# A change to a kernel

A Trainium2 kernel in raw Bass. Each change is traced through the code before it is run; then its result is given, and at the end why.

## The inputs

From the reference program:

~~~python
kernel_name = 'mk_vit_tower_postln_d1_tok_img768_r4_c46509'
~~~

The reference program's inputs, by name, type and shape:

~~~text
x: float32 [64, 3, 96, 96]
L0_tok_ln_gamma: float32 [3840]
L0_tok_ln_beta: float32 [3840]
L0_tok_W: float32 [192, 3840]
L0_tok_b: float32 [192]
L0_attn_Wq: float32 [192, 192]
L0_attn_bq: float32 [192]
L0_attn_Wk: float32 [192, 192]
L0_attn_bk: float32 [192]
L0_attn_Wv: float32 [192, 192]
L0_attn_bv: float32 [192]
L0_attn_rel_table: float32 [255, 192]
L0_attn_Wpk: float32 [192, 192]
L0_attn_bpk: float32 [192]
L0_attn_Wpq: float32 [192, 192]
L0_attn_bpq: float32 [192]
L0_attn_Wo: float32 [192, 192]
L0_attn_bo: float32 [192]
L0_ffn_g1: float32 [192]
L0_ffn_b1: float32 [192]
L0_ffn_g2: float32 [192]
L0_ffn_b2: float32 [192]
L0_ffn_Wr: float32 [192]
L0_ffn_br: float32 []
L0_ffn_Wq: float32 [192, 192]
L0_ffn_bq: float32 [192]
L0_ffn_Wk: float32 [192, 192]
L0_ffn_bk: float32 [192]
L0_ffn_Wv: float32 [192, 192]
L0_ffn_bv: float32 [192]
L0_ffn_Wo: float32 [192, 192]
L0_ffn_bo: float32 [192]
L0_ffn_Wm: float32 [192, 192]
L0_ffn_bm: float32 [192]
L0_ffn_W1: float32 [192, 768]
L0_ffn_bf1: float32 [768]
L0_ffn_W2: float32 [768, 192]
L0_ffn_bf2: float32 [192]
~~~

## The kernel

This version passes the check below. Parts that the changes do not touch are left out, as marked.

~~~python
from contextlib import ExitStack
import concourse.bass as bass
from concourse import mybir
F32 = mybir.dt.float32
ALU = mybir.AluOpType
ACT = mybir.ActivationFunctionType
AX = mybir.AxisListType
P = 128
B = 64
GRID = 6
T = GRID * GRID
D = 192
HALF = D // 2
# ... lines 14 to 16 left out
CH = 3
# ... lines 18 to 20 left out
NT = B * T // P
TPR = NT // GRID
TOK = B * T
CHUNK = TPR * P
# ... lines 25 to 27 left out
NQ = NB // 2 + 1
ROW = CH * NQ * B
# ... lines 30 to 32 left out
PAIRS = B // 2
NSEL = 5
SLOT = NSEL + 1
# ... lines 36 to 41 stand in the diff
        def sb(name, shape):
            return ctx.enter_context(nc.sbuf_tensor(name, shape, F32))
        def sem(name):
            return ctx.enter_context(nc.semaphore(name))
        ax = sb("arena_x", [P, NB * ROW])
        aqk = sb("arena_qk", [P, 6 * TOK + 2])
        aht = sb("arena_ht", [HALF, 2 * TOK])
        nat = sb("nat", [P, NT, D])
        ann = sb("arena_nn", [P, NT * D])
        arg = sb("arena_ring", [P, 2 * ROW + 48])
# ... lines 52 to 58 stand in the diff
        st = sb("st", [P, 128])
        ident = cs[:, 0:P]
        ident2 = cs[:, P:2 * P]
# ... lines 62 to 67 stand in the diff
            k = 2 * COLS.index(name) + m
            return colb[:, k:k + 1]
        xs = ax[:, :].rearrange("p (r c q b) -> p r c q b", r=NB, c=CH, q=NQ)
        wraw = aqk[:, 0:WRAW * D].rearrange("p (k o) -> p k o", o=D)
        o0 = WRAW * D
        wg = aqk[:, o0:o0 + WCH * (D + 1)].rearrange("p (a s c o) -> p a s c o", a=4, s=2, c=CH)
        wgf = aqk[:, o0:o0 + WCH * (D + 1)].rearrange("p (k o) -> p k o", o=D + 1)
        o0 += WCH * (D + 1)
        wgc = aqk[:, o0:o0 + 6 * D].rearrange("p (a c o) -> p a c o", a=2, c=CH)
        o0 += 6 * D
        esum = [aqk[:, o0 + 2 * k * QW:o0 + (2 * k + 1) * QW] for k in range(2)]
        usum = [aqk[:, o0 + (2 * k + 1) * QW:o0 + (2 * k + 2) * QW] for k in range(2)]
        side1 = aqk[:, o0 + 4 * QW:o0 + 5 * QW]
        assert o0 + 5 * QW <= 6 * TOK
        gams = sb("gams", [P, WRAW])
        bets = sb("bets", [P, WRAW])
        rsq = ann[:, 0:6 * QW].rearrange("p (s q) -> p s q", s=6)
        ssum = ann[:, 6 * QW:6 * QW + 2 * CHUNK].rearrange("p (s c) -> p s c", s=2)
        sq = arg[:, 0:2 * ROW].rearrange("p (s c q) -> p s c q", s=2, c=CH)
        swb = sb("swb", [P, D])
        cb = sb("cb", [P, D])
        red = sb("red", [P, 2, D])
        ones = sb("ones", [P, P])
        ht = aht[:, :].rearrange("p (m t) -> p m t", m=2)
        qt = aqk[0:HALF, 0:2 * TOK].rearrange("p (m t b) -> p m t b", m=2, t=T)
        ke = aqk[0:HALF, 2 * TOK:6 * TOK].rearrange("p (m e t b) -> p m e t b", m=2, e=2, t=T)
        cmat = ax[0:B, 0:T * HT_COLS].rearrange("p (i h j) -> p i h j", i=T, j=T)
        vz = ann[:, 4 * HT_COLS:4 * HT_COLS + 8 * D].rearrange("p (s e o) -> p s e o", s=4, e=2)
        cring = ann[:, 0:4 * HT_COLS].rearrange("p (s n c) -> p s n c", s=2, n=2)
        sring = ann[:, 4 * HT_COLS:7 * HT_COLS].rearrange("p (s c) -> p s c", s=3)
        ptr = arg[0:2 * T, 0:1200].rearrange("p (s k c) -> p s k c", s=2, k=6)
        vbd = arg[0:2 * T, 1200:1200 + 8 * D].rearrange("p (s n o) -> p s n o", s=2, n=4)
        ot = aht[:, :].rearrange("p (m t b) -> p m t b", m=2, t=T)
        relts = arg[0:HALF, 0:4 * REL].rearrange("p (v m r) -> p v m r", v=2, m=2)
        pks = arg[0:HALF, 4 * REL:8 * REL].rearrange("p (v m r) -> p v m r", v=2, m=2)
        mx = st[:, 64:100].rearrange("p (s h) -> p s h", s=3)
        rs = sb("rs", [P, 3, H])
        stats = sb("stats", [P, TPR, 6])
        mv = sb("mv", [P, TPR, 2])
        nhalf = sb("nhalf", [P, 2 * TPR])
        rst = sb("rst", [P, TPR])
        norm = ann[:, :].rearrange("p (n o) -> p n o", o=D)
        nt_ = ht
        kt = aqk[0:HALF, 2 * TOK:4 * TOK].rearrange("p (m t b) -> p m t b", m=2, t=T)
        ktf = aqk[0:HALF, 2 * TOK:4 * TOK].rearrange("p (m t) -> p m t", m=2)
        FFC = 5 * D + 1 + FF
        wf = aqk[0:HALF, 4 * TOK:4 * TOK + 2 * FFC].rearrange("p (m o) -> p m o", m=2)
        w2s = aqk[:, 4 * TOK + 2 * FFC:6 * TOK + 2].rearrange("p (k o) -> p k o", o=D)
        WQ, WK, WV, WO, WM, W1 = 0, D, 2 * D, 3 * D + 1, 4 * D + 1, 5 * D + 1
        less = aqk[:, 0:T * T].rearrange("p (t u) -> p t u", u=T)
# ... lines 118 to 125 stand in the diff
        o1 += 2 * NSEL * B
        asel = arg[:, o1:o1 + 3 * D].rearrange("p (s o) -> p s o", o=D)
        o1 += 3 * D
# ... lines 129 to 135 stand in the diff
        v2s = ax[:, o2:o2 + NT * (D + 1)].rearrange("p (n o) -> p n o", o=D + 1)
        W2X = 64 + T
        s2x = ax[:, o2:o2 + PAIRS * W2X].rearrange("p (n j) -> p n j", j=W2X)
        o2 += NT * (D + 1)
        vj = ax[0:W2X, o2:o2 + PAIRS * D].rearrange("p (b o) -> p b o", o=D)
        o2 += PAIRS * D
        gt = ax[0:HALF, o2:o2 + 2 * (SLOT + 1) * B].rearrange("p (m s b) -> p m s b", m=2, b=B)
        o2 += 2 * (SLOT + 1) * B
        qs = ax[0:HALF, o2:o2 + 2 * NSEL * B].rearrange("p (m s b) -> p m s b", m=2, b=B)
# ... lines 145 to 162 stand in the diff
        rsum = sb("rsum", [P, 2])
# ... lines 164 to 169 stand in the diff
        s_gb = sem("gamma_beta_in")
        s_x = [sem(f"x_in{k}") for k in range(7)]
# ... lines 172 to 236 left out
        n_ready = sem("normed_ready")
# ... lines 238 to 242 left out
        x2_ready = sem("mix_ready")
# ... lines 244 to 253 left out
        zz_ready = sem("zz_ready")
        z_ps = sem("z_ps")
# ... lines 256 to 264 stand in the diff
        qe_ready = sem("qe_ready")
        pm_ps = sem("pooled_ps")
        pm_ready = sem("pooled_ready")
        l2_ps = sem("logits_ps")
# ... lines 269 to 273 left out
        c2_ps = sem("context_ps")
        c2_ready = sem("context_ready")
# ... lines 276 to 283 stand in the diff
        n2_ready = sem("n2_ready")
        n2_ps = sem("n2T_ps")
# ... lines 286 to 296 left out
        block = ctx.enter_context(nc.Block())
# ... lines 298 to 307 left out
        def _(sp):
            sp.dma_start(gams[:, :], gam).then_inc(s_gb, 16)
            sp.dma_start(bets[:, :], bet).then_inc(s_gb, 16)
            def load_w(k):
                sp.dma_start(wraw[:, 6 * k:6 * k + 6, :], wtok[:, 6 * k:6 * k + 6, :]).then_inc(s_w[k], 16)
            for k in (1, 4, 2, 3, 0):
                load_w(k)
            for k in range(2, len(XCH)):
                load_x(sp, k)
            sp.dma_start(bias[:, :, :], brow.partition_broadcast(P)).then_inc(s_bias, 16)
            sp.dma_start(colb[:, :], col).then_inc(s_bias, 16)
            sp.dma_start(bf1s[:, :], bf1).then_inc(s_bias, 16)
            sp.dma_start(brs[:, :], br.to_broadcast([P, 1])).then_inc(s_bias, 16)
            sp.dma_start(wat[:, :, :, :], watt).then_inc(s_wat, 16)
            sp.wait_ge(rsq_ready, NB)
            sp.dma_start(relts, relt).then_inc(s_rel, 16)
            for ip in range(T // 2):
                sp.wait_ge(c_ready, 2 * ip + 2)
                sp.dma_start(cd[:, 2 * ip:2 * ip + 2, :],
                             ax[0:B, 2 * ip * HT_COLS:(2 * ip + 2) * HT_COLS].rearrange("p (i c) -> p i c", i=2)
# ... lines 328 to 333 stand in the diff
                for ib in range(2):
                    sp.dma_start(cring[64 * ib:64 * ib + T, g % 2, :, :],
                                 cd[4 * g + ib:4 * g + ib + 3:2, :, :].rearrange("n i c -> i n c")
                                 ).then_inc(c_in[g % 2], 16)
            def load_v(g):
                if g >= 2:
                    sp.wait_ge(o_ps, 2 * g - 2)
                for e in range(2):
                    sp.dma_start(vbd[T * e:T * e + T, g % 2, :, :],
# ... lines 343 to 345 left out
            for g in range(PAIRS // 2):
                if g + 1 < PAIRS // 2:
                    load_c(g + 1)
                if g == 0:
                    for k in range(4):
                        sp.wait_ge(vz_out[k], 16 * len(range(k, NT, 4)))
                load_v(g)
            sp.wait_ge(s_ps, PAIRS)
            sp.dma_start(wf, wffn).then_inc(s_wf, 16)
# ... lines 355 to 360 stand in the diff
            sp.wait_ge(v2_out, 16 * GRID)
            sp.wait_ge(vj_zero, 1)
# ... lines 363 to 369 stand in the diff
        @block.tensor
        def _(pe):
# ... lines 372 to 384 left out
            def tok_row(i):
                rows = window(i)
                for k in range(7):
                    if XCH[k][0] <= rows[-1][1] < XCH[k][1]:
                        pe.wait_ge(s_x[k], 32)
                if i == 0:
                    for a, r in rows:
# ... lines 392 to 395 left out
                else:
                    pe.wait_ge(wg_ready, 8)
                    for n in range(TPR * i, TPR * i + TPR):
                        if n >= 2 * TPR:
                            pe.wait_ge(h_ready, n - 2 * TPR + 1)
                        for a, r in rows:
                            tok_product(n, a, r, (a, r) == rows[0], (a, r) == rows[-1])
# ... lines 403 to 408 left out
            def h_turn(n):
# ... lines 410 to 412 left out
                for m in range(2):
                    mm = pe.transpose(bank[0:HALF, 6 + n % 2, m * P:(m + 1) * P],
                                      nat[:, n, m * HALF:(m + 1) * HALF], ident)
# ... lines 416 to 431 left out
            pe.wait_ge(h_ready, NT)
# ... lines 433 to 440 left out
            for i in range(GRID):
                pe.wait_ge(ht_ready, TPR * (i + 1))
                for which in range(2):
                    for m in range(2):
# ... lines 445 to 451 left out
                        for kk in range(2):
                            mm = pe.matmul(bank[0:HALF, u % 6, 0:CHUNK], wat[:, which, kk, m * HALF:(m + 1) * HALF],
                                           ht[:, kk, i * CHUNK:(i + 1) * CHUNK], start=(kk == 0), stop=(kk == 1))
# ... lines 455 to 484 left out
            for n in range(NT):
# ... lines 486 to 501 left out
            def turn(n):
                pe.wait_ge(s_nrm, n + 1)
                if n >= 2:
                    pe.wait_ge(pt_sb, n - 1)
                for k in range(6):
# ... lines 507 to 513 stand in the diff
                    pe.wait_ge(o_sb, n)
                for ib in range(2):
                    for m in range(2):
                        for g in range(GQ):
                            mm = pe.matmul(bank[32 * g:32 * g + 32, 7, (2 * m + ib) * T:(2 * m + ib + 1) * T],
                                           vbd[:, n // 2 % 2, 2 * (n % 2) + ib, m * HALF + 32 * g:m * HALF + 32 * g + 32],
                                           ptr[:, n % 2, 2 * g + m, 64 * ib:64 * ib + T], start=True, stop=True)
                mm.then_inc(o_ps, 1)
            pe.wait_ge(sbank_zero, 1)
            pe.wait_ge(c_ready, T)
            for n in range(PAIRS + 3):
                if n < PAIRS:
                    scores(n)
# ... lines 527 to 533 stand in the diff
                        pe.wait_ge(r_ready, n - 1)
                    for m in range(2):
                        mm = pe.matmul(bank[:, n % 2, 0:D], ot[:, m, 2 * n:2 * n + 2, :].rearrange("p t b -> p (t b)"),
                                       wat[:, 3, m, :], start=(m == 0), stop=(m == 1))
                    mm.then_inc(wo_ps, 1)
            def n_turn(i):
                if i >= 2:
                    pe.wait_ge(nt_ready, 2 * (i - 1))
                for n in range(TPR * i, TPR * i + TPR):
                    pe.wait_ge(n_ready, n + 1)
                    for m in range(2):
                        mm = pe.transpose(bank[0:HALF, 4 + 2 * (i % 2) + m, n % TPR * P:n % TPR * P + P],
                                          norm[:, n, m * HALF:(m + 1) * HALF], ident)
# ... lines 547 to 566 left out
            for i in range(GRID):
                if i == 1:
                    pe.wait_ge(zz_ready, 1)
                    pe.matmul(bank[:, 6, 0:T], ident2, zz[:, :, :].rearrange("p e n -> p (e n)"),
                              start=True, stop=True).then_inc(z_ps, 1)
                for m in range(2):
# ... lines 573 to 575 left out
                    else:
                        pe.wait_ge(r_ready, NT)
                    for kk in range(2):
# ... lines 579 to 585 stand in the diff
                    pe.wait_ge(v2_ready, NT)
                for kk in range(2):
# ... lines 588 to 603 stand in the diff
                for kk in range(2):
# ... lines 605 to 611 stand in the diff
                               wf[:, kk, WM:WM + D], start=(kk == 0), stop=(kk == 1))
            mm.then_inc(pm_ps, 1)
            pe.wait_ge(qe_ready, 7)
            pe.wait_ge(k2_ready, 2 * GRID)
            for n in range(PAIRS):
# ... lines 617 to 621 left out
                if n % 12 == 11 or n == PAIRS - 1:
                    mm.then_inc(l2_ps, 1)
            def turn2(k):
# ... lines 625 to 627 left out
                for n in range(4):
                    mm = pe.transpose(bank[0:W2X, 4 + k % 2, n * P:(n + 1) * P], s2x[:, 4 * k + n, :], ident)
# ... lines 630 to 650 left out
            pe.wait_ge(pm_ready, 1)
            for k in range(3):
                rows = P if k < 2 else B
                for m in range(2):
# ... lines 655 to 667 stand in the diff
                for n in range(TPR * i, TPR * i + TPR):
                    pe.wait_ge(n2_ready, n + 1)
                    for m in range(2):
                        mm = pe.transpose(bank[0:HALF, 2 + m, n % TPR * P:n % TPR * P + P],
                                          mrg[:, 2 + i % 2, n % TPR, m * HALF:(m + 1) * HALF], ident)
                mm.then_inc(n2_ps, 1)
            def ffn1(i):
                pe.wait_ge(n2t_ready, 2 * (i + 1))
                for k in range(FF // P):
# ... lines 677 to 679 left out
                    for kk in range(2):
                        mm = pe.matmul(bank[:, 4 + u % 2, 0:CHUNK], wf[:, kk, W1 + k * P:W1 + (k + 1) * P],
                                       nt_[:, kk, i * CHUNK:(i + 1) * CHUNK], start=(kk == 0), stop=(kk == 1))
                    mm.then_inc(f1_ps, 1)
            def ffn2(n):
# ... lines 685 to 687 left out
                    pe.wait_ge(y_ready, n - 1)
                for k in range(FF // P):
# ... lines 690 to 700 stand in the diff
                    for n in range(TPR * (i - 2), TPR * (i - 1)):
                        ffn2(n)
# ... lines 703 to 705 left out
        def _(dve):
# ... lines 707 to 712 left out
            def gained(k):
                dve.wait_ge(s_w[k], 16)
                scale = gams[:, 6 * k:6 * k + 6].unsqueeze(2).to_broadcast([P, 6, D])
                dst = wgf[:, 6 * k:6 * k + 6, 0:D] if k < 4 else wgc.rearrange("p a c o -> p (a c) o")
                return dve.tensor_tensor(dst, wraw[:, 6 * k:6 * k + 6, :], scale, ALU.mult)
# ... lines 718 to 730 left out
            def channel_sum(r):
                dve.wait_ge(sq_ready, r + 1)
                dve.tensor_reduce(rsq[:, r % 6, :], sq[:, r % 2, :, :].rearrange("p c q -> p q c"), AX.X,
                                  ALU.add).then_inc(rsq_ready, 1)
            def window_squares(i):
# ... lines 736 to 738 left out
                dve.scalar_tensor_tensor(side1, esum[i % 2], sidem[:, 1:2], usum[i % 2], ALU.mult, ALU.add).then_inc(ss_part, 1)
                dve.scalar_tensor_tensor(esum[i % 2], esum[i % 2], sidem[:, 0:1], usum[i % 2], ALU.mult,
                                         ALU.add).then_inc(ss_part, 1)
                dve.wait_ge(ss_part, 2 * i + 2)
                dve.tensor_tensor(ssum[:, i % 2, :], side1[:, 0:CHUNK], esum[i % 2][:, B:B + CHUNK], ALU.add).then_inc(ss_ready, 1)
            def tok_out(i):
# ... lines 745 to 748 left out
                dve.tensor_scalar(neg, raw[:, :, D], -1.0 / PDIM, None, ALU.mult).then_inc(tstat, 1)
                dve.tensor_scalar(e2, raw[:, :, D + 8], 1.0 / PDIM, EPS, ALU.mult, ALU.add).then_inc(tstat, 1)
                dve.wait_ge(tstat, 3 * i + 2)
                dve.tensor_tensor(msq, neg, neg, ALU.mult).then_inc(tstat, 1)
                dve.wait_ge(tstat, 3 * i + 3)
                dve.tensor_tensor(var, e2, msq, ALU.subtract).then_inc(tvar, 1)
                for jj in range(TPR):
                    n = TPR * i + jj
                    dve.scalar_tensor_tensor(nat[:, n, :], swb[:, :], st[:, jj:jj + 1], raw[:, jj, 0:D],
                                             ALU.mult, ALU.add).then_inc(tcent, 1)
                dve.wait_ge(trstd, i + 1)
                for jj in range(TPR):
                    n = TPR * i + jj
                    dve.wait_ge(tcent, n + 1)
                    dve.scalar_tensor_tensor(nat[:, n, :], nat[:, n, :], rst[:, jj:jj + 1], cb[:, :],
                                             ALU.mult, ALU.add).then_inc(h_ready, 1)
# ... lines 765 to 769 left out
            dve.tensor_reduce(red[:, 0, :], wgf[:, :, 0:D].rearrange("p k o -> p o k"), AX.X, ALU.add).then_inc(red_ready, 1)
# ... lines 771 to 773 left out
            dve.tensor_reduce(red[:, 1, :], wraw.rearrange("p k o -> p o k"), AX.X, ALU.add).then_inc(red_ready, 1)
# ... lines 775 to 797 left out
            for v in range(2):
                for m in range(2):
                    dve.tensor_tensor(bdt[:, v, m, :, :],
                                      pks[:, v, m, :].unsqueeze(1).to_broadcast([HALF, 6, REL]),
                                      hmask.unsqueeze(2).to_broadcast([HALF, 6, REL]), ALU.mult).then_inc(bd_ready, 1)
            dve.wait_ge(tok_ps, NT)
            dve.memset(ann[:, :], 0.0).then_inc(ring_zero, 1)
            dve.wait_ge(ring_zero, 1)
            for i in range(GRID):
                for m in range(2):
                    dve.wait_ge(qk_ps, 4 * i + 3 + m)
                    for e in range(2):
                        dve.tensor_scalar(ke[:, m, e, GRID * i:GRID * i + GRID, :],
                                          bank[0:HALF, (4 * i + 2 + m) % 6, 0:CHUNK].rearrange("p (t b) -> p t b", b=B),
                                          colb[:, 2 + m:3 + m], emask[:, e:e + 1], ALU.add, ALU.mult).then_inc(k_ready, 1)
# ... lines 813 to 835 left out
            for k in range(4):
                dve.wait_ge(vz_out[k], 16 * len(range(k, NT, 4)))
            def v3(t):
                return t.rearrange("p (h j) -> p h j", j=T)
            def total(n):
                dve.wait_ge(s_exp, n + 1)
                dve.tensor_reduce(rs[0:100, n % 3, :], v3(sring[0:100, n % 3, :]), AX.X, ALU.add).then_inc(s_tot, 1)
                dve.wait_ge(s_tot, n + 1)
                dve.reciprocal(rs[0:100, n % 3, :], rs[0:100, n % 3, :]).then_inc(s_inv, 1)
            for n in range(PAIRS):
# ... lines 846 to 853 left out
                dve.tensor_reduce(mx[0:100, n % 3, :], v3(sring[0:100, n % 3, :]), AX.X, ALU.max).then_inc(s_max, 1)
# ... lines 855 to 858 left out
            def step(ins):
                steps[0] += 1
                ins.then_inc(dve_step, 1)
            def settle():
                dve.wait_ge(dve_step, steps[0])
            def moments(k, i, src):
                for j in range(TPR):
                    step(dve.bn_stats(stats[:, j, :], src[:, TPR * i + j, :]))
                settle()
                for j in range(TPR):
                    step(dve.bn_aggr(lnb[:, k, TPR * i + j, 0:2], stats[:, j, :]))
                settle()
            def lnv(k, i, c):
                return lnb[:, k, TPR * i:TPR * i + TPR, c]
            def centre(k, dst, src, n, c=2):
                return dve.tensor_scalar(dst, src, lnb[:, k, n, 0:1], lnb[:, k, n, c:c + 1], ALU.subtract, ALU.mult)
            def resid(i):
# ... lines 876 to 882 left out
                dve.tensor_scalar(lnv(0, i, 3), lnv(0, i, 1), 1.0 + EPS, EPS * EPS, ALU.mult, ALU.add).then_inc(ln_var, 1)
            def n_norm(i):
                dve.wait_ge(ln_rstd, i + 1)
                for n in range(TPR * i, TPR * i + TPR):
                    centre(0, norm[:, n, :], nat[:, n, :], n, 3).then_inc(n_ready, 1)
                dve.scalar_tensor_tensor(nb1[:, TPR * i:TPR * i + TPR], lnv(0, i, 0), -1.0, lnv(0, i, 2), ALU.mult,
                                         ALU.mult).then_inc(nb_ready, 1)
# ... lines 890 to 895 left out
            dve.tensor_scalar(nbr[:, :], brs[:, :], -1.0, None, ALU.mult).then_inc(nbr_ready, 1)
            dve.wait_ge(v2_ready, NT)
            for e in range(2):
                ins = dve.tensor_scalar(zz[:, e, :], v2s[:, :, D], sidem[:, e:e + 1], None, ALU.mult)
            ins.then_inc(zz_ready, 1)
            dve.wait_ge(z_exp, 1)
            step(dve.tensor_scalar(rt[:, :], rt[:, :], 1.0, None, ALU.add))
            settle()
            step(dve.reciprocal(sc[:, :].rearrange("p (n e) -> p e n", e=2), rt[:, :].rearrange("p (e n) -> p e n", e=2)))
            settle()
            inner = sc[:, :].unsqueeze(1).to_broadcast([P, T, T])
            outer = sc[:, :].unsqueeze(2).to_broadcast([P, T, T])
            step(dve.tensor_tensor(less, inner, outer, ALU.is_lt))
            step(dve.tensor_tensor(same, inner, outer, ALU.is_equal))
            step(dve.tensor_reduce(rsum[:, 0:1], sc[:, :], AX.X, ALU.add))
            settle()
            dve.wait_ge(s_low, 16)
            step(dve.tensor_tensor(same, same, lows, ALU.mult))
            step(dve.tensor_scalar(rsum[:, 1:2], rsum[:, 0:1], 1e-6, None, ALU.add))
            settle()
            step(dve.tensor_tensor(less, less, same, ALU.add))
# ... lines 917 to 941 stand in the diff
            step(dve.tensor_copy(gt[:, :, SLOT, :], bank[0:HALF, 4:6, SLOT * B:(SLOT + 1) * B]))
            settle()
            for m in range(2):
                step(dve.scalar_tensor_tensor(gt[:, m, NSEL, :], bank[0:HALF, 4 + m, NSEL * B:SLOT * B], fcol("g1", m),
                                              gt[:, m, SLOT, :], ALU.mult, ALU.add))
            settle()
            dve.tensor_copy(gt[:, :, SLOT, :], gt[:, :, NSEL, :]).then_inc(pg_ready, 1)
            dve.wait_ge(q2_sb, 2)
            for k in range(6):
                dve.tensor_scalar(qe[:, :, :, NSEL * k:NSEL * k + NSEL].rearrange("p m b s -> p m s b"), qs[:, :, :, :],
                                  hmask[:, k:k + 1], None, ALU.mult).then_inc(qe_ready, 1)
            dve.wait_ge(pm_ps, 1)
            dve.tensor_copy(pm, bank[:, 3, 0:D]).then_inc(pm_ready, 1)
            for k in range(3):
                n0, n1 = 12 * k, min(12 * k + 12, PAIRS)
                raw = bank[:, k, 0:(n1 - n0) * T].rearrange("p (n j) -> p n j", j=T)
                dve.wait_ge(l2_ps, k + 1)
                step(dve.tensor_reduce(mx2[:, 0, n0:n1], raw, AX.X, ALU.max))
                settle()
                dve.tensor_tensor(s2[:, n0:n1, :], raw, mx2[:, 0, n0:n1].unsqueeze(2).to_broadcast([P, n1 - n0, T]),
                                  ALU.subtract).then_inc(l2_cent, 1)
            for k in range(3):
                n0, n1 = 12 * k, min(12 * k + 12, PAIRS)
                dve.wait_ge(l2_exp, k + 1)
                step(dve.tensor_reduce(mx2[:, 1, n0:n1], s2[:, n0:n1, :], AX.X, ALU.add))
                settle()
                step(dve.reciprocal(mx2[:, 1, n0:n1], mx2[:, 1, n0:n1]))
                settle()
                if k == 0:
                    dve.wait_ge(sx_zero, 1)
                for ib in range(2):
                    p0, p1 = 64 * ib, 64 * ib + 64
                    dve.tensor_tensor(s2x[p0:p1, n0:n1, p0:p0 + T], s2[p0:p1, n0:n1, :],
                                      mx2[p0:p1, 1, n0:n1].unsqueeze(2).to_broadcast([64, n1 - n0, T]),
                                      ALU.mult).then_inc(l2_ready, 1)
            for k in range(PAIRS // 4):
                dve.wait_ge(c2_ps, k + 1)
                step(dve.tensor_tensor(otmp[:, k % 2, :, :].rearrange("p n (h s) -> p n h s", s=NSEL),
                                       bank[0:HALF, 6 + k % 2, :].rearrange("p (n c) -> p n c", c=32)[:, :, 0:30].rearrange("p n (h s) -> p n h s", s=NSEL),
                                       hmask.unsqueeze(1).unsqueeze(3).to_broadcast([HALF, 16, 6, NSEL]), ALU.mult))
                settle()
                for m in range(2):
                    ins = dve.tensor_reduce(o2t[:, m, :, 8 * k:8 * k + 8].rearrange("p s b -> p b s"),
                                            otmp[:, k % 2, 8 * m:8 * m + 8, :].rearrange("p n (h s) -> p n s h", s=NSEL),
                                            AX.X, ALU.add)
                    ins.then_inc(c2_ready, 1)
            dve.wait_ge(c2_ready, PAIRS // 2)
# ... lines 989 to 995 stand in the diff
                dve.tensor_tensor(asel[0:rows, k, :], bank[0:rows, 3 + k, 0:D], brow_bc("bo2")[0:rows, :], ALU.add).then_inc(as_ready, 1)
            def merged(i):
# ... lines 998 to 1000 left out
                for n in tiles:
                    step(dve.scalar_tensor_tensor(mrg[:, 0, n % TPR, :], pm, own[:, 0, n:n + 1], mixed[:, n, :], ALU.mult, ALU.add))
                settle()
                for n in tiles:
# ... lines 1005 to 1013 stand in the diff
            def n2_norm(i):
                dve.wait_ge(ln2_rstd, i + 1)
                if i >= 2:
                    dve.wait_ge(n2_ps, i - 1)
                for n in range(TPR * i, TPR * i + TPR):
                    centre(1, mrg[:, 2 + i % 2, n % TPR, :], norm[:, n, :], n).then_inc(n2_ready, 1)
# ... lines 1020 to 1039 left out
        def _(act):
            for k in range(2):
                load_x(act, k)
            act.dma_start(cs[:, :], cst).then_inc(s_cst, 16)
# ... lines 1044 to 1072 left out
            for n in range(NT):
# ... lines 1074 to 1086 left out
            act.wait_ge(v_ps, NT)
            act.wait_ge(bd_ready, 4)
            for n in range(PAIRS + 3):
                if n < PAIRS:
                    act.wait_ge(s_sub, n + 1)
                    act.activation(sring[0:100, n % 3, :], sring[0:100, n % 3, :], ACT.Exp,
                                   scale=float((3 * DH) ** -0.5)).then_inc(s_exp, 1)
# ... lines 1094 to 1097 left out
            def router_exp():
                act.wait_ge(z_ps, 1)
                act.wait_ge(nbr_ready, 1)
                act.activation(rt[:, :], bank[:, 6, 0:T], ACT.Exp, scale=-1.0, bias=nbr[:, :]).then_inc(z_exp, 1)
            def turned(i, ps_ready, sb_ready, b, gain, shift):
                act.wait_ge(ps_ready, i + 1)
                for m in range(2):
                    act.activation(nt_[:, m, i * CHUNK:(i + 1) * CHUNK], bank[0:HALF, b + m, 0:CHUNK], ACT.Identity,
# ... lines 1106 to 1115 left out
            for u in range(2 * GRID):
                i, m = u // 2, u % 2
                act.wait_ge(k2_ps, u + 1)
                act.activation(ktf[:, m, i * CHUNK:(i + 1) * CHUNK], bank[0:HALF, u % 2, 0:CHUNK], ACT.Identity,
# ... lines 1120 to 1128 stand in the diff
                               bias=fcol("bq2", m)).then_inc(q2_sb, 1)
            for k in range(3):
                n0, n1 = 12 * k, min(12 * k + 12, PAIRS)
                act.wait_ge(l2_cent, k + 1)
                act.activation(s2[:, n0:n1, :], s2[:, n0:n1, :], ACT.Exp, scale=float(DH ** -0.5)).then_inc(l2_exp, 1)
            for k in range(PAIRS // 4):
                act.wait_ge(t2_ps, k + 1)
# ... lines 1136 to 1141 stand in the diff
                    u = 6 * i + k
                    act.wait_ge(f1_ps, u + 1)
                    act.activation(hid[:, i % 3, k, :], bank[:, 4 + u % 2, 0:CHUNK], ACT.Gelu,
                                   bias=bf1s[:, k:k + 1]).then_inc(f1_ready, 1)
        @block.gpsimd
        def _(pool):
# ... lines 1148 to 1156 left out
            def beta_w():
# ... lines 1158 to 1160 left out
                pool.tensor_tensor(wraw, wraw, bets[:, :].unsqueeze(2).to_broadcast([P, WRAW, D]), ALU.mult).then_inc(wb_ready, 1)
# ... lines 1162 to 1179 left out
            for n in range(PAIRS + 1):
                if n < PAIRS:
                    pool.wait_ge(s_max, n + 1)
                    sv = sring[0:100, n % 3, :].rearrange("p (h j) -> p h j", j=T)
                    pool.tensor_tensor(sv, sv, mx[0:100, n % 3, :].unsqueeze(2).to_broadcast([100, H, T]),
                                       ALU.subtract).then_inc(s_sub, 1)
                if n:
# ... lines 1187 to 1189 left out
                    pool.tensor_tensor(sv, sv, rs[0:100, k % 3, :].unsqueeze(2).to_broadcast([100, H, T]),
                                       ALU.mult).then_inc(s_nrm, 1)
                if n < NT:
# ... lines 1193 to 1202 left out
            pool.memset(vj[32:64, :, :], 0.0).then_inc(vj_zero, 1)
            pool.wait_ge(v2_out, 16 * GRID)
# ... lines 1205 to 1233 stand in the diff
                if i >= 2:
                    rstd(2, i - 2, ln3_var, ln3_rstd)
# ... lines 1236 to 1243 stand in the diff
    from concourse.bass_utils import run_bass_kernel_spmd
    x = a["x"].reshape(B, CH, NB, 8, NQ - 1, 2, 8)
    xh = np.stack([x[:, :, :, :, :, 1, :], x[:, :, :, :, :, 0, :]]).transpose(0, 4, 6, 3, 2, 5, 1)
    xh = xh.reshape(P, NB, CH, NQ - 1, B)
    def pack(w):
# ... lines 1249 to 1259 left out
        return np.concatenate(chunks, axis=1)
    def split(w):
# ... lines 1262 to 1268 stand in the diff
    consts[:, 2 * P:2 * P + 6] = (p[:, None] // DH) % 8 == np.arange(6)[None, :]
    consts[:, 2 * P + 6:2 * P + 8] = (p[:, None] // DH) % 2 == np.arange(2)[None, :]
# ... lines 1271 to 1276 stand in the diff
                  "g1": F + "g1", "b1": F + "b1", "g2": F + "g2", "b2": F + "b2", "bv2": F + "bv"}
    arrays = {
# ... lines 1279 to 1282 left out
        "watt": np.stack([split(a[A + n]) for n in ("Wq", "Wk", "Wv", "Wo", "Wpk", "Wpq")], axis=1),
        "relt": np.stack([split(rel[::-1].T), split(rel.T)], axis=1),
        "wffn": np.concatenate([split(a[F + n]) for n in ("Wq", "Wk", "Wv", "Wr", "Wo", "Wm", "W1")], axis=2),
        "w2": a[F + "W2"].reshape(FF // P, P, D).transpose(1, 0, 2),
        "brow": np.stack([a[rows[n]] for n in BIAS_ROWS]),
        "col": np.concatenate([a[by_feature[n]].reshape(2, HALF).T for n in COLS], axis=1),
        "bf1": a[F + "bf1"].reshape(FF // P, P).T,
        "br": a[F + "br"].reshape(1, 1),
        "cst": consts,
        "lower": (t[None, :] < t[:, None]).astype(np.float32).reshape(1, T, T),
# ... lines 1293 to 1295 left out
    for name, v in arrays.items():
        feed[f"in_{name}"] = np.ascontiguousarray(v)
        args.append(nc.dram_tensor(f"in_{name}", feed[f"in_{name}"].shape, F32, kind="ExternalInput").ap())
    args.append(nc.dram_tensor("out_0", (B, T, D), F32, kind="ExternalOutput").ap())
# ... lines 1300 to 1302 left out
~~~

## The check

Each version is built for the chip and then run in the instruction-level simulator with its race detector on. The run must end, and the outputs must be finite and agree with the reference within bounds. A version can fail by a data race, a semaphore race, a deadlock, NaN or inf, wrong values, a read of memory that it has not written, or a refusal by the build. The simulator fills memory that was never written with NaN and refuses most reads of bytes that still belong to an earlier tile.

## Change 1, to the kernel above

~~~diff
--- before.py
+++ after.py
@@ -36,6 +36,7 @@
 BIAS_ROWS = ["tok_b", "bv1", "bo1", "b1", "bm", "bo2", "bf2"]
 COLS = ["bq1", "bk1", "bpk", "bpq", "bq2", "bk2", "g1", "b1", "g2", "b2", "bv2"]
 WCH = 24
+NMIX = 9
 WRAW = WCH + 6
 def build(nc, x, wtok, gam, bet, watt, relt, wffn, w2, brow, col, bf1, br, cst, lower, out):
     with ExitStack() as ctx:
@@ -52,7 +53,7 @@
         wat = sb("wat", [HALF, 6, 2, D])
         bdt = sb("bdt", [HALF, 2, 2, 6, REL])
         bias = sb("bias", [P, len(BIAS_ROWS), D])
-        cs = sb("cs", [P, 2 * P + 6 + 2 + 2])
+        cs = sb("cs", [P, 2 * P + 6 + 2 + 2 + 1 + T])
         colb = sb("colb", [HALF, 2 * len(COLS)])
         bf1s = sb("bf1s", [P, FF // P])
         brs = sb("brs", [P, 1])
@@ -62,6 +63,8 @@
         hmask = cs[0:HALF, 2 * P:2 * P + 6]
         emask = cs[0:HALF, 2 * P + 6:2 * P + 8]
         sidem = cs[:, 2 * P + 8:2 * P + 10]
+        imgc = cs[:, 2 * P + 10:2 * P + 11]
+        rowc = cs[:, 2 * P + 11:2 * P + 11 + T]
         def brow_bc(name):
             return bias[:, BIAS_ROWS.index(name), :]
         def fcol(name, m):
@@ -118,8 +121,8 @@
         same = aqk[:, T * T:2 * T * T].rearrange("p (t u) -> p t u", u=T)
         lows = aqk[:, 2 * T * T:3 * T * T].rearrange("p (t u) -> p t u", u=T)
         qe = aqk[0:HALF, 0:2 * B * 32].rearrange("p (m b c) -> p m b c", m=2, c=32)
-        dring = arg[:, 0:3 * SLOT * B].rearrange("p (s k b) -> p s k b", s=3, k=SLOT)
-        o1 = 3 * SLOT * B
+        pwd = arg[:, 0:NT * B].rearrange("p (n b) -> p n b", b=B)
+        o1 = NT * B
         s2 = arg[:, 0:PAIRS * T].rearrange("p (n j) -> p n j", j=T)
         assert PAIRS * T <= o1
         o2t = arg[0:HALF, o1:o1 + 2 * NSEL * B].rearrange("p (m s b) -> p m s b", m=2, b=B)
@@ -129,7 +132,8 @@
         pm = arg[:, o1:o1 + D]
         o1 += D
         wdiag = arg[:, o1:o1 + B]
-        assert o1 + B <= 2 * ROW + 48
+        o1 += B
+        assert o1 <= 2 * ROW + 48
         mixed = ax[:, 0:NT * D].rearrange("p (n o) -> p n o", o=D)
         o2 = NT * D
         hid = ax[:, o2:o2 + 3 * FF // P * CHUNK].rearrange("p (s k t) -> p s k t", s=3, t=CHUNK)
@@ -145,18 +149,21 @@
         o2 += 2 * NSEL * B
         pt2 = ax[0:W2X, o2:o2 + 2 * 4 * P].rearrange("p (s n c) -> p s n c", s=2, n=4)
         assert o2 + 8 * P <= NB * ROW
-        otmp = aqk[0:HALF, 18 * P:18 * P + 960].rearrange("p (s n c) -> p s n c", s=2, n=16)
-        dtr = aqk[:, 0:6 * 3 * P].rearrange("p (s k c) -> p s k c", s=6, k=3)
-        mrg = aqk[:, 18 * P:18 * P + 4 * TPR * D].rearrange("p (v n o) -> p v n o", v=4, n=TPR)
+        otmp = aqk[0:HALF, 12 * D:12 * D + 960].rearrange("p (s n c) -> p s n c", s=2, n=16)
+        scr = aqk[:, 0:12 * D].rearrange("p (n o) -> p n o", o=D)
+        gsb = aqk[:, 3 * T * T:3 * T * T + 3 * D].rearrange("p (k o) -> p k o", o=D)
+        mrg = aqk[:, 12 * D:12 * D + 4 * TPR * D].rearrange("p (v n o) -> p v n o", v=4, n=TPR)
         lnb = sb("lnb", [P, 3, NT, 4])
         nb1 = sb("nb1", [P, NT])
         wsum = sb("wsum", [P, 1])
         zz = sb("zz", [P, 2, NT])
         sc = sb("sc", [P, T])
         rt = sb("rt", [P, T])
-        oh = sb("oh", [P, SLOT, T])
-        gsl = sb("gsl", [P, SLOT, NT])
+        pw = sb("pw", [P, NT])
+        rt2 = sb("rt2", [P, T])
         ohs = sb("ohs", [P, 3, T])
+        idxf = sb("idxf", [P, 4])
+        idx = ctx.enter_context(nc.sbuf_tensor("idx", [P, 4], mybir.dt.uint32))
         own = sb("own", [P, 2, NT])
         nbr = sb("nbr", [P, 1])
         mx2 = sb("mx2", [P, 2, PAIRS])
@@ -164,6 +171,8 @@
         bank = ctx.enter_context(nc.psum_tensor("bank", [P, 8, 512], F32))
         vd = nc.dram_tensor("v_scratch", [TOK, 2 * D], F32, kind="Internal").ap()
         v2d = nc.dram_tensor("v2_scratch", [TOK, D], F32, kind="Internal").ap()
+        nd = nc.dram_tensor("normed_scratch", [TOK, D], F32, kind="Internal").ap()
+        sd = nc.dram_tensor("chosen_scratch", [TOK, D], F32, kind="Internal").ap()
         cd = nc.dram_tensor("c_scratch", [B, T, HT_COLS], F32, kind="Internal").ap()
         s_cst = sem("consts_in")
         s_w = [sem(f"wtok_in{k}") for k in range(5)]
@@ -256,9 +265,14 @@
         nbr_ready = sem("nbr_ready")
         z_exp = sem("z_exp")
         dve_step = sem("dve_step")
-        oh_ready = sem("onehot_ready")
-        d_ready = sem("gather_diag_ready")
-        d_used = sem("gather_diag_used")
+        oh_ready = sem("pool_diag_ready")
+        nd_out = sem("normed_out")
+        idx_ready = sem("indices_ready")
+        g_in = sem("chosen_in")
+        gt_ps = sem("chosenT_ps")
+        zero_out = sem("chosen_scratch_zero")
+        sc_out = sem("chosen_out")
+        sc_in = [sem(f"chosen_tiles_in{k}") for k in range(4)]
         g_ready = sem("gathered_ready")
         q2_ps = sem("q2_ps")
         q2_sb = sem("q2_sb")
@@ -276,8 +290,6 @@
         ctx_ready = sem("context_with_bias")
         as_ps = sem("chosen_ps")
         as_ready = sem("chosen_ready")
-        dt_ready = sem("scatter_diag_ready")
-        mg_ps = sem("merge_ps")
         h2_ready = sem("h2_ready")
         ln2_var = sem("ln2_var")
         ln2_rstd = sem("ln2_rstd")
@@ -328,6 +340,10 @@
                              ).then_inc(c_out, 16)
             sp.wait_ge(c_out, 16 * (T // 2))
             sp.wait_ge(ring_zero, 1)
+            for k in range(2):
+                sp.dma_start(sd.rearrange("(k n p) o -> k p n o", k=2, p=P)[k],
+                             ann[:, 0:9 * D].rearrange("p (n o) -> p n o", o=D)).then_inc(zero_out, 16)
+            sp.wait_ge(zero_out, 32)
             def load_c(g):
                 if g >= 2:
                     sp.wait_ge(s_sum, 2 * g - 2)
@@ -355,6 +371,9 @@
             sp.dma_start(w2s, w2).then_inc(s_wf, 16)
             sp.dma_start(lows, lower.partition_broadcast(P)).then_inc(s_low, 16)
             for i in range(GRID):
+                sp.wait_ge(n_ready, TPR * (i + 1))
+                sp.dma_start(nd[i * CHUNK:(i + 1) * CHUNK, :].rearrange("(n p) o -> p n o", p=P),
+                             norm[:, TPR * i:TPR * i + TPR, :]).then_inc(nd_out, 16)
                 sp.wait_ge(v2_ready, TPR * (i + 1))
                 sp.dma_start(v2d[i * CHUNK:(i + 1) * CHUNK, :].rearrange("(n p) o -> p n o", p=P),
                              v2s[:, TPR * i:TPR * i + TPR, 0:D]).then_inc(v2_out, 16)
@@ -363,7 +382,17 @@
             for ib in range(2):
                 sp.dma_start(vj[64 * ib:64 * ib + T, :, :],
                              v2d.rearrange("(t n e) o -> e t n o", t=T, e=2)[ib]).then_inc(vj_in, 16)
+            def load_chosen(i):
+                if i >= 4:
+                    sp.wait_ge(h2_ready, TPR * (i - 3))
+                sp.dma_start(scr[:, TPR * (i % 4):TPR * (i % 4) + TPR, :],
+                             sd[i * CHUNK:(i + 1) * CHUNK, :].rearrange("(n p) o -> p n o", p=P)).then_inc(sc_in[i % 4], 16)
+            sp.wait_ge(sc_out, 48)
+            for i in range(4):
+                load_chosen(i)
             for n in range(NT):
+                if n in (0, TPR):
+                    load_chosen(4 + n // TPR)
                 sp.wait_ge(y_out, n + 1)
                 sp.dma_start(out[:, 2 * n:2 * n + 2, :].rearrange("b t o -> t b o"), nat[:, n, :]).then_inc(s_out, 16)
             sp.wait_ge(s_out, 16 * NT)
@@ -507,7 +536,7 @@
                     mm = pe.transpose(bank[0:2 * T, 3 + 2 * (n % 2) + k // 3, (k % 3) * 100:(k % 3) * 100 + 100],
                                       sring[0:100, n % 3, k * 2 * T:(k + 1) * 2 * T], ident[0:100, 0:100])
                 mm.then_inc(pt_ps, 1)
-            def mix(n):
+            def blend(n):
                 pe.wait_ge(pt_sb, n + 1)
                 pe.wait_ge(v_in[n // 2 % 2], 32 * (n // 4 + 1))
                 if n:
@@ -527,7 +556,7 @@
                 if 0 <= n - 2 < PAIRS:
                     turn(n - 2)
                 if n >= 3:
-                    mix(n - 3)
+                    blend(n - 3)
             def wo(i):
                 for n in range(TPR * i, TPR * i + TPR):
                     if n >= 2:
@@ -579,7 +608,10 @@
                         mm = pe.matmul(bank[0:HALF, u % 2, 0:CHUNK], wf[:, kk, WK + m * HALF:WK + (m + 1) * HALF],
                                        nt_[:, kk, i * CHUNK:(i + 1) * CHUNK], start=(kk == 0), stop=(kk == 1))
                     mm.then_inc(k2_ps, 1)
-            for n in range(NT):
+            def mix(n):
+                if n == NMIX:
+                    pe.wait_ge(pm_ready, 1)
+                    pe.wait_ge(as_ready, 3)
                 if n >= 2:
                     pe.wait_ge(x2_ready, n - 1)
                 else:
@@ -588,16 +620,23 @@
                     mm = pe.matmul(bank[:, 2 + n % 2, 0:D], nt_[:, kk, n * P:(n + 1) * P], wf[:, kk, WM:WM + D],
                                    start=(kk == 0), stop=(kk == 1))
                 mm.then_inc(x2_ps, 1)
-            pe.wait_ge(oh_ready, 1)
+            for n in range(NMIX):
+                mix(n)
+            pe.wait_ge(oh_ready, 2)
             for m in range(2):
                 pe.matmul(bank[0:HALF, 4 + m, SLOT * B:(SLOT + 1) * B], brow_bc("b1")[:, m * HALF:(m + 1) * HALF], wdiag,
                           start=True, stop=True)
-            for n in range(NT):
-                pe.wait_ge(d_ready, n + 1)
+            for m in range(2):
+                for n in range(NT):
+                    mm = pe.matmul(bank[0:HALF, 4 + m, NSEL * B:SLOT * B], norm[:, n, m * HALF:(m + 1) * HALF], pwd[:, n, :],
+                                   start=(n == 0), stop=(n == NT - 1))
+            pe.wait_ge(g_in, 48)
+            for k in range(3):
+                rows = P if k < 2 else B
                 for m in range(2):
-                    mm = pe.matmul(bank[0:HALF, 4 + m, 0:SLOT * B], norm[:, n, m * HALF:(m + 1) * HALF],
-                                   dring[:, n % 3, :, :].rearrange("p k b -> p (k b)"), start=(n == 0), stop=(n == NT - 1))
-                mm.then_inc(d_used, 1)
+                    mm = pe.transpose(bank[0:HALF, 4 + m, k * P:k * P + rows], gsb[0:rows, k, m * HALF:(m + 1) * HALF],
+                                      ident[0:rows, 0:rows])
+            mm.then_inc(gt_ps, 1)
             pe.wait_ge(z_exp, 1)
             pe.wait_ge(g_ready, 2)
             for m in range(2):
@@ -605,7 +644,7 @@
                     mm = pe.matmul(bank[0:HALF, 6 + m, 0:NSEL * B], wf[:, kk, WQ + m * HALF:WQ + (m + 1) * HALF],
                                    gt[:, kk, 0:NSEL, :].rearrange("p s b -> p (s b)"), start=(kk == 0), stop=(kk == 1))
                 mm.then_inc(q2_ps, 1)
-            pe.wait_ge(x2_ready, NT)
+            pe.wait_ge(x2_ready, NMIX)
             pe.wait_ge(pg_ready, 1)
             for kk in range(2):
                 mm = pe.matmul(bank[:, 3, 0:D], gt[:, kk, NSEL:NSEL + 2, :].rearrange("p s b -> p (s b)"),
@@ -655,13 +694,8 @@
                     mm = pe.matmul(bank[0:rows, 3 + k, 0:D], o2t[:, m, :, :].rearrange("p s b -> p (s b)")[:, k * P:k * P + rows],
                                    wf[:, m, WO:WO + D], start=(m == 0), stop=(m == 1))
                 mm.then_inc(as_ps, 1)
-            def scatter(n):
-                pe.wait_ge(dt_ready, n + 1)
-                if n >= 2:
-                    pe.wait_ge(h2_ready, n - 1)
-                for k in range(3):
-                    mm = pe.matmul(bank[:, n % 2, 0:D], dtr[:, n % 6, k, :], asel[:, k, :], start=(k == 0), stop=(k == 2))
-                mm.then_inc(mg_ps, 1)
+            for n in range(NMIX, NT):
+                mix(n)
             def n2_turn(i):
                 if i:
                     pe.wait_ge(n2t_ready, 2 * i)
@@ -690,11 +724,7 @@
                     mm = pe.matmul(bank[:, 6 + n % 2, 0:D], hid[:, i % 3, k, j * P:(j + 1) * P], w2s[:, k, :],
                                    start=(k == 0), stop=(k == FF // P - 1))
                 mm.then_inc(f2_ps, 1)
-            pe.wait_ge(as_ready, 4)
-            for i in range(GRID + 2):
-                if i < GRID:
-                    for n in range(TPR * i, TPR * i + TPR):
-                        scatter(n)
+            for i in range(1, GRID + 2):
                 if 1 <= i <= GRID:
                     n2_turn(i - 1)
                 if i >= 2:
@@ -917,25 +947,30 @@
             step(dve.reciprocal(rsum[:, 0:1], rsum[:, 1:2]))
             settle()
             step(dve.tensor_reduce(rt[:, :], less, AX.X, ALU.add))
-            step(dve.tensor_scalar(oh[:, NSEL, :], sc[:, :], rsum[:, 0:1], None, ALU.mult))
             settle()
-            for k in range(NSEL):
-                step(dve.tensor_scalar(oh[:, k, :], rt[:, :], float(k), None, ALU.is_equal))
+            step(dve.tensor_scalar(rt2[:, :], rt[:, :], sidem[:, 1:2], None, ALU.subtract))
             settle()
+            for k in range(3):
+                step(dve.scalar_tensor_tensor(ohs[:, k, :], rt2[:, :], float(2 * k), rowc, ALU.is_equal, ALU.mult))
+            settle()
+            step(dve.tensor_reduce(idxf[:, 0:3], ohs[:, :, :], AX.X, ALU.add))
+            settle()
+            dve.tensor_scalar(idx[:, 0:3], idxf[:, 0:3], imgc, float(TOK - 1), ALU.add, ALU.min).then_inc(idx_ready, 1)
+            for e in range(2):
+                lo, hi = 64 * e, 64 * e + 64
+                step(dve.tensor_scalar(pw[lo:hi, :], sc[lo:hi, e:T:2], rsum[lo:hi, 0:1], None, ALU.mult))
+            settle()
+            step(dve.tensor_reduce(wsum[:, :], pw[:, :], AX.X, ALU.add))
+            dve.tensor_tensor(pwd, ident2[:, 0:B].unsqueeze(1).to_broadcast([P, NT, B]),
+                              pw[:, :].unsqueeze(2).to_broadcast([P, NT, B]), ALU.mult).then_inc(oh_ready, 1)
+            settle()
+            dve.tensor_scalar(wdiag, ident2[:, 0:B], wsum[:, 0:1], None, ALU.mult).then_inc(oh_ready, 1)
             for e in range(2):
                 lo, hi = 64 * e, 64 * e + 64
                 step(dve.tensor_copy(own[lo:hi, 0, :], sc[lo:hi, e:T:2]))
                 step(dve.tensor_scalar(own[lo:hi, 1, :], rt[lo:hi, e:T:2], float(NSEL), None, ALU.is_ge))
-                step(dve.tensor_copy(gsl[lo:hi, :, :], oh[lo:hi, :, e:T:2]))
-            step(dve.tensor_copy(ohs[0:64, :, :], oh[0:64, 0:NSEL:2, :]))
-            step(dve.tensor_copy(ohs[64:128, 0:2, :], oh[64:128, 1:4:2, :]))
-            step(dve.memset(ohs[64:128, 2, :], 0.0))
-            settle()
-            step(dve.tensor_reduce(wsum[:, :], gsl[:, NSEL, :], AX.X, ALU.add))
-            settle()
-            dve.tensor_scalar(wdiag, ident2[:, 0:B], wsum[:, 0:1], None, ALU.mult).then_inc(oh_ready, 1)
             dve.memset(qe[:, :, :, 30:32], 0.0).then_inc(qe_ready, 1)
-            dve.wait_ge(d_used, NT)
+            dve.wait_ge(gt_ps, 1)
             for m in range(2):
                 dve.tensor_scalar(gt[:, m, 0:NSEL, :], bank[0:HALF, 4 + m, 0:NSEL * B].rearrange("p (s b) -> p s b", b=B),
                                   fcol("g1", m), fcol("b1", m), ALU.mult, ALU.add).then_inc(g_ready, 1)
@@ -989,7 +1024,6 @@
             for m in range(2):
                 o = o2t[:, m, :, :].rearrange("p s b -> p (s b)")
                 dve.tensor_scalar(o, o, fcol("bv2", m), None, ALU.add).then_inc(ctx_ready, 1)
-            dve.memset(asel[64:128, 2, :], 0.0).then_inc(as_ready, 1)
             for k in range(3):
                 rows = P if k < 2 else B
                 dve.wait_ge(as_ps, k + 1)
@@ -1005,9 +1039,9 @@
                     step(dve.scalar_tensor_tensor(mrg[:, 1, n % TPR, :], mrg[:, 0, n % TPR, :], own[:, 1, n:n + 1], nat[:, n, :],
                                                   ALU.mult, ALU.add))
                 settle()
+                dve.wait_ge(sc_in[i % 4], 16 * (i // 4 + 1))
                 for n in tiles:
-                    dve.wait_ge(mg_ps, n + 1)
-                    dve.tensor_tensor(norm[:, n, :], bank[:, n % 2, 0:D], mrg[:, 1, n % TPR, :], ALU.add).then_inc(h2_ready, 1)
+                    dve.tensor_tensor(norm[:, n, :], scr[:, n % 12, :], mrg[:, 1, n % TPR, :], ALU.add).then_inc(h2_ready, 1)
                 dve.wait_ge(h2_ready, TPR * (i + 1))
                 moments(1, i, norm)
                 dve.tensor_scalar(lnv(1, i, 2), lnv(1, i, 1), EPS, None, ALU.add).then_inc(ln2_var, 1)
@@ -1120,9 +1154,11 @@
                                bias=fcol("bk2", m)).then_inc(k2_ready, 1)
                 if u == 3:
                     router_exp()
-            for n in range(NT):
+            def mix_out(n):
                 act.wait_ge(x2_ps, n + 1)
                 act.copy(mixed[:, n, :], bank[:, 2 + n % 2, 0:D]).then_inc(x2_ready, 1)
+            for n in range(NMIX):
+                mix_out(n)
             for m in range(2):
                 act.wait_ge(q2_ps, m + 1)
                 act.activation(qs[:, m, :, :].rearrange("p s b -> p (s b)"), bank[0:HALF, 6 + m, 0:NSEL * B], ACT.Identity,
@@ -1136,6 +1172,8 @@
                 if k >= 2:
                     act.wait_ge(c2_ps, k - 1)
                 act.copy(pt2[:, k % 2, :, :].rearrange("p n c -> p (n c)"), bank[0:W2X, 4 + k % 2, :]).then_inc(t2_ready, 1)
+            for n in range(NMIX, NT):
+                mix_out(n)
             for i in range(GRID):
                 turned(i, n2_ps, n2t_ready, 2, "g2", "b2")
                 for k in range(FF // P):
@@ -1205,29 +1243,29 @@
             pool.wait_ge(zz_ready, 1)
             pool.wait_ge(vj_zero, 1)
             pool.memset(s2x, 0.0).then_inc(sx_zero, 1)
-            pool.wait_ge(oh_ready, 1)
-            for n in range(NT):
-                if n >= 3:
-                    pool.wait_ge(d_used, n - 2)
-                pool.tensor_tensor(dring[:, n % 3, :, :], gsl[:, :, n:n + 1].to_broadcast([P, SLOT, B]),
-                                   ident2[:, 0:B].unsqueeze(1).to_broadcast([P, SLOT, B]), ALU.mult).then_inc(d_ready, 1)
-            for n in range(NT):
+            pool.wait_ge(nd_out, 16 * GRID)
+            pool.wait_ge(idx_ready, 1)
+            for k in range(3):
+                rows = P if k < 2 else B
+                pool.indirect_dma_start(gsb[0:rows, k, :], None, nd, bass.IndirectOffsetOnAxis(ap=idx[0:rows, k:k + 1], axis=0)
+                                        ).then_inc(g_in, 16)
+            def shift_mix(n):
                 pool.wait_ge(x2_ready, n + 1)
                 pool.tensor_tensor(mixed[:, n, :], mixed[:, n, :], brow_bc("bm"), ALU.add).then_inc(mb_ready, 1)
-            pool.wait_ge(l2_ps, 3)
-            def spread(n):
-                if n >= 6:
-                    pool.wait_ge(mg_ps, n - 5)
-                pool.tensor_tensor(dtr[:, n % 6, :, :].rearrange("p k (e b) -> p k e b", e=2),
-                                   ident2.rearrange("p (e b) -> p e b", e=2).unsqueeze(1).to_broadcast([P, 3, 2, B]),
-                                   ohs[:, :, 2 * n:2 * n + 2].unsqueeze(3).to_broadcast([P, 3, 2, B]), ALU.mult).then_inc(dt_ready, 1)
+            for n in range(NMIX):
+                shift_mix(n)
+            for k in range(3):
+                rows = P if k < 2 else B
+                pool.wait_ge(as_ready, k + 1)
+                pool.indirect_dma_start(sd, bass.IndirectOffsetOnAxis(ap=idx[0:rows, k:k + 1], axis=0), asel[0:rows, k, :], None
+                                        ).then_inc(sc_out, 16)
+            for n in range(NMIX, NT):
+                shift_mix(n)
             def residual(n):
                 pool.wait_ge(h2_ready, n + 1)
                 pool.tensor_tensor(nat[:, n, :], nat[:, n, :], norm[:, n, :], ALU.add).then_inc(res_part, 1)
                 pool.wait_ge(res_part, n + 1)
                 pool.tensor_tensor(nat[:, n, :], nat[:, n, :], brow_bc("bf2"), ALU.add).then_inc(res_ready, 1)
-            for n in range(2 * TPR):
-                spread(n)
             for i in range(GRID + 2):
                 if i < GRID:
                     rstd(1, i, ln2_var, ln2_rstd)
@@ -1236,8 +1274,6 @@
                 if i < GRID:
                     for n in range(TPR * i, TPR * i + TPR):
                         residual(n)
-                    for n in range(TPR * (i + 2), min(TPR * (i + 3), NT)):
-                        spread(n)
 def kernel(**a):
     import numpy as np
     import concourse.bacc as bacc
@@ -1262,7 +1298,7 @@
         return w.reshape(2, HALF, -1).transpose(1, 0, 2)
     A, F = "L0_attn_", "L0_ffn_"
     rel = a[A + "rel_table"][127 - (T - 1):127 + T]
-    consts = np.zeros((P, 2 * P + 10), np.float32)
+    consts = np.zeros((P, 2 * P + 11 + T), np.float32)
     p = np.arange(P)
     consts[:, 0:P] = np.eye(P)
     consts[:, P:2 * P] = p[:, None] % 64 == p[None, :] % 64
@@ -1271,6 +1307,8 @@
     consts[:, 2 * P + 8] = p < 64
     consts[:, 2 * P + 9] = p >= 64
     t = np.arange(T)
+    consts[:, 2 * P + 10] = p % B
+    consts[:, 2 * P + 11:] = B * t
     rows = {"tok_b": "L0_tok_b", "bv1": A + "bv", "bo1": A + "bo", "b1": F + "b1",
             "bm": F + "bm", "bo2": F + "bo", "bf2": F + "bf2"}
     by_feature = {"bq1": A + "bq", "bk1": A + "bk", "bpk": A + "bpk", "bpq": A + "bpq", "bq2": F + "bq", "bk2": F + "bk",
~~~

### Trace

1. Hunks in order.
- Constants: NMIX=9; `cs` grows by 37 columns (`imgc`, `rowc`).
- Arenas: `dring` becomes `pwd` (arg 0:1152); `dtr` becomes `scr` (aqk 0:2304); `gsb` is new at aqk 3*T*T; `otmp`/`mrg` start at 12*D; `oh`, `gsl` go; `pw`, `rt2`, `idxf`, `idx` (uint32), and DRAM `nd`, `sd` come.
- Semaphores: `d_ready`, `d_used`, `dt_ready`, `mg_ps` go; `nd_out`, `idx_ready`, `g_in`, `gt_ps`, `zero_out`, `sc_out`, `sc_in[4]` come.
- SP: zeroes `sd` from `ann`, stores `norm` to `nd`, loads `scr`.
- PE: `mix` split 9+9, pooled matmul with `pwd`, transposes of `gsb` into banks 4 and 5, `scatter` removed.
- DVE: index arithmetic, `pwd`, `wdiag`, merge from `scr`; memset of `asel` removed.
- ACT: `mix_out` split. Pool: three gathers, three scatters, `shift_mix` split. Host: new constants.

2. Sizes. T=36, B=64, D=192, P=128, NT=18, TPR=3, CHUNK=384, TOK=2304. `mx` is 36 columns over 3 slots, so H=12, HT_COLS=432. Old `o1` was 3*6*64=1152, the new one is 18*64=1152. `assert PAIRS * T <= o1` gives 1152<=1152. Then 640, 576, 192, 64 take `o1` to 2624. The image side is 96, so NB=12, NQ=7, ROW=1344 and the limit is 2736. It fits. 12*D=2304 equals 18*P, so `otmp` and `mrg` do not move.

3. Zeroing `sd`. SP waits `ring_zero`, then reads `ann[:, 0:9*D]`, columns 0:1728, exactly `cring`. Could a ring load overwrite the source during the read? `sp.wait_ge(zero_out, 32)` stands before `load_c`, and 32 is the sum of both DMAs, so no partial count passes. The `vz` region starts at 1728 and is outside the source.

4. Index values. `rt` holds the rank of each token. For p<64, `rt2` is rank; for p>=64 it is rank-1. Comparing with 0, 2, 4 selects slots 0, 2, 4 below and 1, 3, 5 above. The product with `rowc` (64*t) sums to 64*t, and `imgc` adds p%64, clamped to 2303. For p=70, k=0, rank-1 token t=10: 640+6=646. `nd` row n*128+e*64+b for t=2n+e is 64*t+b: the same row. For k=2 only rows 0:64 are used, slot 4. The fp32 values are small integers, so the uint32 result is exact. `asel` rows are (s b) in pieces of 128, which agrees.

5. Gather waits. Pool waits `nd_out` at 96, six DMAs of 16, so all of `nd` has landed, and `idx_ready` at 1 before the three gathers. PE waits `g_in` at 48, again the full sum. This covers producers and consumers of `gsb` as named. The physical columns remain.

6. Columns of `gsb`: `aqk[:, 3 * T * T:3 * T * T + 3 * D]` is 3888:4464. `less` is 0:1296, `same` 1296:2592, `lows` 2592:3888, so these are clear. `kt` starts at 4608, clear. `qe = aqk[0:HALF, 0:2 * B * 32]` is 0:4096 on partitions 0:96, so 3888:4096 belongs to both. Is `qe` touched while `gsb` is live?

7. The seven `qe` increments: six come after `dve.wait_ge(q2_sb, 2)`, and that chain passes through `gt_ps`, hence after the transposes. The other is `dve.memset(qe[:, :, :, 30:32], 0.0).then_inc(qe_ready, 1)`, which stands before `dve.wait_ge(gt_ps, 1)`. An element lies at m*2048+b*32+c. First trip m=0, b=0: 30, 31, below 3888. Middle trip m=1, b=56: 2048+1792+30=3870, still below. For m=1, b=57: 2048+1824+30=3902, inside `gsb[:, 0, :]` as features 14 and 15. Last, b=63: 4094 and 4095, inside `gsb[:, 1, :]` (4080:4272), features 14 and 15 again. So seven pairs of columns on 96 partitions are hit.

8. Is that memset ordered with the gathers? `idx_ready` is incremented several instructions before the memset, so Pool may issue the gather before or after it. Pool's only waits there are `nd_out`, from SP after `n_ready`, and `idx_ready`. DVE does not wait on `g_in` before the memset. `oh_ready` reaches PE, not Pool, and is raised by `wdiag` before the memset. `qe_ready` is waited on by PE only much later. Between memset and gather writes, and between memset and PE's transpose reads, no edge exists. If the memset lands after the gather, features of the chosen tokens become 0; in the other order only unused padding columns change. The overlap is unordered either way. In the earlier version, nothing occupied 3888:4096 at that moment, since `dtr` ended at 2304 and was filled after `l2_ps`.

9. PSUM after the split. Mix tiles 9..17 alternate banks 3 and 2 after `pm_ready` and `as_ready` 3, so the chosen outputs in banks 3..5 are evacuated. Could `n2_turn(0)` write banks 2, 3 while ACT copies tiles 16, 17? `n2_ready` needs `ln2_rstd`, which Pool produces in `rstd(1, 0, ...)` after `shift_mix(17)` waited `x2_ready` 18. That closes it. In banks 4 and 5, the b1, pooled and transpose groups follow one another completely on PE, so a later start flag hurts no open sum.

10. Pooled weights: `pw[lo:hi]` takes `sc[.., e:T:2]`, so column n is token 2n+e, and `pwd` places it at b=p%64, the right reduction. `s2` reuses `pwd` only after `l2_ps`, later on PE.

11. Scatters: each waits `as_ready` k+1; rows are unique through the tie-break. SP waits `sc_out` 48 before loading. `scr` slots 0:2304 overlay `qe`, whose PE reads precede `as_ps`. Slot reuse: `load_chosen(4)` waits `h2_ready` 3 and `load_chosen(5)` waits 6, with wait values 16*(i//4+1)=32 on `sc_in[0]` and `sc_in[1]`. No cycle appears: PE, ACT and Pool put the split at the same place.

12. Weighing. Indices, counts, banks and space hold. The fault met first is the unordered overlap of the `qe` padding memset with the gather into `gsb` at aqk columns 3902..4095, and with the transposes that read it. It exists on every schedule as a missing order; wrong values are only a possible consequence. The forecast is that the race detector reports a data race in `arena_qk`.

Verdict before the run: it fails with a data race (chance of passing: 4 in 100).

### Result

The version failed with a data race.

~~~text
RaceCondition: Single-core race (core 0)
WRITE(arena_qk) without proper synchronization with prior op WRITE(arena_qk) that updates chosen_in to 16, but this WRITE only waited on chosen_in >= 0. The prior op is SDMA packets on SWDGE queue 0 (qPoolDynamic) engines 0,1,2,3,4,5,6,7,8,9,10,11,12,13,14,15 (#0 on engine 0).
Prior Instruction I-5369 :  PL DMACopy out=[dt.float32@arena_qk_set+3888:[[13826, 128], [1, 192]]] in=[dt.float32@normed_scratch_set:[[192, 2304], [1, 192]], dt.uint32@idx_set:[[4, 128], [1, 1]], R[Pool_last_index_5367]] queue=qPoolDynamic mode=Copy oob_is_err=True cce_op=AluOpType.bypass single_packet=False ant_dge_precooked=False  update:S[chosen_in]+=16
Current Instruction I-4071 : DVE Memset out=[dt.float32@arena_qk_set+30:[[13826, 96], [32, 128], [1, 2]]] mode=Const constant=0  update:S[qe_ready]++1
~~~

## Trying a fix

Steps 6 to 8 found this fault. I-5369 is the first gather, writing `gsb[:, 0, :]` at `arena_qk` +3888 for 192 columns; I-4071 is the Memset of `qe[:, :, :, 30:32]` from +30. The "chosen_in >= 0" means that DVE has no wait behind the gather's 16 in `g_in`.

~~~diff
--- before.py
+++ after.py
@@ -970,6 +970,6 @@
                 step(dve.tensor_copy(own[lo:hi, 0, :], sc[lo:hi, e:T:2]))
                 step(dve.tensor_scalar(own[lo:hi, 1, :], rt[lo:hi, e:T:2], float(NSEL), None, ALU.is_ge))
+            dve.wait_ge(gt_ps, 1)
             dve.memset(qe[:, :, :, 30:32], 0.0).then_inc(qe_ready, 1)
-            dve.wait_ge(gt_ps, 1)
             for m in range(2):
                 dve.tensor_scalar(gt[:, m, 0:NSEL, :], bank[0:HALF, 4 + m, 0:NSEL * B].rearrange("p (s b) -> p s b", b=B),
~~~

PE waits `g_in` at 48, transposes `gsb`, then raises `gt_ps`; behind that wait the memset follows all gather writes and all transpose reads. Nothing before `gt_ps` needs `qe_ready`, whose total stays 7, so no cycle appears. No space moves. The remaining risk is a fault that the first stop hid, chiefly the three scatters into `sd`, which have no order among themselves and rely on distinct rows. Chance of passing: 80 in 100.

The patched version passed the check.

The run confirms that the wait moved ahead of the memset closes the reported pair, and that no scatter fault stood behind it; the patched version was not run on a chip. The patch cures the fault. The order is needed, since the transposes read the overlapped columns too. It gives up the memset's freedom to run beside the gathers, the transposes and the pooled matmuls in front of them. Any later place before the six masked `qe` writes would also do.

## Why change 1 failed

The deciding rule, from the message and the code, is that a DMA's write and another engine's overlapping write need an ordering wait, and that a buffer's last readers must be done before another view overwrites it. Before the change the memset needed no wait behind a gather: no gather wrote `arena_qk` in that phase. A chip can be harmed: the overview page of the Trainium skill calls unsynchronised access to one memory a real hazard, and a memset landing after the gather and before the transposes zeroes chosen features. How often that happens was not measured.

The trace in hindsight. The forecast was right, by the real cause. Steps 6 to 8 decided it: the extent of `qe` against `gsb`, the hand-run memset columns, then the missing wait.

The result bears out step 8 for the gather and memset pair. The memset against the transposes that read `gsb` is the trace's second pair; the message does not name it, and the wait on `gt_ps` orders it too. The closings in steps 3, 9, 10 and 11 agree with the patched version, which passed with those lines unchanged.

To carry over. When a new buffer is carved from a shared arena, compare its columns with the full extent of every live view, strided padding memsets included. Then find the wait that orders each overlapping write with the DMA that fills the buffer and with the reads that empty it.
